# Transformer layer with two attention blocks and two mixture-of-experts feed-forward blocks

A Trainium2 kernel in raw Bass for eight cores, and a series of changes to it. Each change is traced through the code, then its result is given.

`build_nc` first records one instruction list per engine in `Rec`, with explicit semaphore waits and increments, and then plays the five lists inside one block. `emit_load` brings in constants and the residual `x`, fills the DRAM buffer `xs` with zeros and starts the bf16 weight casts. Each attention or feed-forward stage is preceded by `emit_ln`, in which VectorE normalises 16 token tiles, TensorE transposes them into PSUM and ScalarE copies them into `xn`. A feed-forward stage routes every token to four of 16 experts, scatters token rows into `xs` by the indices in `sli`, runs 80 blocks of 128 rows, stores them to `ys`, and gathers them back in `combine`. Within a stage the order comes from tokens (a semaphore and a count); between stages `barrier()` makes each engine drain the semaphores it owns and then wait on `ph`.

## The inputs

The reference program's inputs, by name, type and shape, before any split over the cores:

~~~text
L0_attn_a_x: float32 [8, 2048, 1024]
L0_attn_a_w_q: float32 [1024, 1024]
L0_attn_a_w_k: float32 [1024, 1024]
L0_attn_a_w_v: float32 [1024, 1024]
L0_attn_a_w_o: float32 [1024, 1024]
L0_attn_b_Wq: float32 [1024, 1024]
L0_attn_b_Wk: float32 [1024, 1024]
L0_attn_b_Wv: float32 [1024, 1024]
L0_attn_b_Wo: float32 [1024, 1024]
L0_ffn_router_w: float32 [16, 1024]
L0_ffn_correction_bias: float32 [16]
L0_ffn_gate_w: float32 [16, 1024, 256]
L0_ffn_up_w: float32 [16, 1024, 256]
L0_ffn_down_w: float32 [16, 256, 1024]
L0_ffn_shared_gate_w: float32 [2048, 1024]
L0_ffn_shared_up_w: float32 [2048, 1024]
L0_ffn_shared_down_w: float32 [1024, 2048]
~~~

## The kernel

This version passes the check below. Parts that the changes do not touch are left out, as marked.

~~~python
import numpy as np
import ml_dtypes
import concourse.bass as bass
import concourse.mybir as mybir
from concourse.bass_utils import run_bass_kernel_spmd
F32 = mybir.dt.float32
BF16 = mybir.dt.bfloat16
AF = mybir.ActivationFunctionType
ALU = mybir.AluOpType
AX = mybir.AxisListType
BF = ml_dtypes.bfloat16
S = 2048
H = 1024
CC = 8
NH = 16
DH = 64
QCA = 512
NT = 16
NB = 80
RW = 2
NQA = 4
QCB = 512
NQB = 4
NE = 16
WINDOW = 256
ENGS = ("t", "v", "s", "g", "y")
ALL_STAGES = ("ln1", "attn_a", "ln2", "ffn1", "ln3", "attn_b", "ln4", "ffn2")
class Rec:
    def __init__(self, nc):
        self.nc = nc
        self.prog = {e: [] for e in ENGS}
        self.cnt = {}
        self.lastwait = {e: {} for e in ENGS}
        self.sems = {}
        self.owner = {}
        self.nbar = 0
        self.pw = [None] * 8
        self.pr = [[] for _ in range(8)]
    def sem(self, name, owner=None):
        self.cnt[name] = 0
        self.owner[name] = owner
    def tok(self, name):
        return (name, self.cnt[name])
    def op(self, eng, fn, waits=(), inc=None, n=1):
        lw = self.lastwait[eng]
        real = []
        for w in waits:
            if w is None:
                continue
            s_, v = w
            if v > 0 and lw.get(s_, 0) < v:
                real.append((s_, v))
                lw[s_] = v
        out_tok = None
        if inc is not None:
            self.cnt[inc] += n
            out_tok = (inc, self.cnt[inc])
        sems = self.sems
        def play(e, real=real, fn=fn, inc=inc, n=n):
            for s_, v in real:
                e.wait_ge(sems[s_], v)
            inst = fn(e)
            if inc is not None:
                if inst is None:
                    e.nop().then_inc(sems[inc], n)
                else:
                    inst.then_inc(sems[inc], n)
        self.prog[eng].append(play)
        return out_tok
    def dma(self, eng, out, in_, sem, waits=()):
        return self.op(eng, lambda e, o=out, i=in_: e.dma_start(out=o, in_=i),
                       waits=waits, inc=sem, n=16)
    def mmw(self, bank, fn, waits=(), start=True, stop=True, nowait=False, noinc=False):
        ws = list(waits)
        if start and not nowait:
            ws += self.pr[bank]
        do_inc = (stop and not noinc) or noinc == "force"
        tok = self.op("t", fn, ws, inc="mm" if do_inc else None)
        if start:
            self.pr[bank] = []
        if stop:
            self.pw[bank] = tok
        return tok
    def takepr(self, bank):
        r = self.pr[bank]
        self.pr[bank] = []
        return list(r)
    def twait(self, waits):
        self.op("t", lambda e: None, waits=waits)
    def prd(self, eng, bank, fn, waits=(), inc=None):
        inc = inc or {"v": "vec", "s": "act"}[eng]
        tok = self.op(eng, fn, list(waits) + [self.pw[bank]], inc=inc)
        self.pr[bank].append(tok)
        return tok
    def prd2(self, eng, banks, fn, waits=(), inc=None):
        inc = inc or {"v": "vec", "s": "act"}[eng]
        tok = self.op(eng, fn, list(waits) + [self.pw[b] for b in banks], inc=inc)
        for b in banks:
            self.pr[b].append(tok)
        return tok
    def barrier(self):
        self.nbar += 1
        target = 5 * self.nbar
        for eng in ENGS:
            own = [(n, self.cnt[n]) for n, o in self.owner.items()
                   if o == eng and self.cnt[n] > 0]
            self.op(eng, lambda e: None, waits=own, inc="ph")
        for eng in ENGS:
            self.op(eng, lambda e: None, waits=[("ph", target)])
        return ("ph", target)
def _blocked(wt):
    c, f = wt.shape
    return np.ascontiguousarray(
        wt.reshape(c // 128, 128, f // 128, 128).transpose(2, 1, 0, 3))
def host_prep(ins):
# ... lines 116 to 154 left out
    d["cbias"] = np.ascontiguousarray(
        np.tile(np.asarray(ins["L0_ffn_correction_bias"]).astype(np.float32), (128, NE)))
# ... lines 157 to 189 left out
    cf[:, 0:16] = 128.0 * np.arange(16)
    cf[:, 16:16 + NB] = np.arange(NB)
    cf[:, 96] = np.arange(128)
    d["cf"] = cf
    return d
def build_nc(stages):
    nc = bass.Bass("TRN2", target_bir_lowering=False)
    ap = {}
    def din(name, shape, dtype=F32):
        ap[name] = nc.dram_tensor(name, list(shape), dtype, kind="ExternalInput").ap()
    AMATS = ("aqm", "akm", "aqr", "akr", "avT", "aoT", "bqT", "bkT", "bvT", "boT")
    din("xin", (NT, 128, H))
    for n in AMATS:
        din(n, (8, 128, 8, 128))
    din("sgsu", (16, 128, 2048))
    din("sd", (8, 128, 2048))
    din("wexp", (NE * 128, 6144))
    din("rwT", (128, 128))
    din("cbias", (128, 256))
    din("csA", (128, S), BF16)
    din("csB", (128, S), BF16)
    din("maska", (128, 4 * QCA), BF16)
    din("maskb", (128, 6 * QCB), BF16)
    din("cbf", (128, 256), BF16)
    din("cf", (128, 128))
    din("selab", (128, 256), BF16)
    yout = nc.dram_tensor("y", [NT, 128, H], F32, kind="ExternalOutput").ap()
    sc = {}
    scw = {}
    for n in AMATS:
        scw[n] = nc.dram_tensor(f"{n}_bf", [8, 128, 1024], BF16, kind="Internal").ap()
    sc["sgsu"] = nc.dram_tensor("sgsu_bf", [16, 128, 2048], BF16, kind="Internal").ap()
    sc["sd"] = nc.dram_tensor("sd_bf", [8, 128, 2048], BF16, kind="Internal").ap()
    sc["wexp"] = nc.dram_tensor("wexp_bf", [NE * 128, 6144], BF16, kind="Internal").ap()
    xs = nc.dram_tensor("xs", [NB * 128, H], BF16, kind="Internal").ap()
    ys = nc.dram_tensor("ys", [NB * 128, H], F32, kind="Internal").ap()
    sb = {}
    def sbt(name, shape, dtype, off=None):
        if off is None:
            sb[name] = nc.alloc_sbuf_tensor(name, list(shape), dtype)
        else:
            sb[name] = nc.alloc_sbuf_tensor_at(name, list(shape), dtype, offset=off)
        return sb[name]
    sbt("x", (128, NT * H), F32)
    sbt("xn", (128, CC * S), BF16)
    sbt("ones_bf", (128, 128), BF16)
    sbt("zt", (128, 512), BF16)
    sbt("eps_sb", (128, 1), F32)
    sbt("onesf", (128, 128), F32)
    sbt("cbf_sb", (128, 256), BF16)
    sbt("cf_sb", (128, 128), F32)
    sbt("lnst", (128, NT * 12), F32)
    sbt("lnmv", (128, NT * 2), F32)
    sbt("lnr", (128, NT), F32)
    ident = sb["cbf_sb"][:, 0:128]
    ltri = sb["cbf_sb"][:, 128:256]
    arena = nc.sbuf_base
    top = nc.sbuf_top
    A = [arena]
    ph_id = [0]
    def ar(name, shape, dtype, align=64):
        nbytes = int(np.prod(shape[1:])) * (2 if dtype == BF16 else 4)
        off = (A[0] + align - 1) // align * align
        assert off + nbytes <= top, f"SBUF arena overflow at {name}: {off+nbytes-top} over"
        A[0] = off + nbytes
        return sbt(f"{name}_{ph_id[0]}", shape, dtype, off=off)
    def ar_at(name, shape, dtype, off):
        return sbt(f"{name}_{ph_id[0]}", shape, dtype, off=off)
    T = [top]
    ar_offs = {}
    def ar_top(name, shape, dtype, align=64):
        nbytes = int(np.prod(shape[1:])) * (2 if dtype == BF16 else 4)
        off = (T[0] - nbytes) // align * align
        assert off >= A[0], (
            f"SBUF top-arena overflow at {name}: off={off} A={A[0]} short={A[0]-off}")
        T[0] = off
        ar_offs[name] = off
        return sbt(f"{name}_{ph_id[0]}", shape, dtype, off=off)
    def ar_reset():
        A[0] = arena
        T[0] = top
        ph_id[0] += 1
    PPf = [nc.alloc_psum_tensor(f"PP{i}", [128, 1024], F32) for i in range(4)]
    P = [PPf[i // 2][:, 512 * (i % 2):512 * (i % 2) + 512] for i in range(8)]
    k = Rec(nc)
    k.sem("mm", "t")
    k.sem("act", "s")
    k.sem("vec", "v")
    k.sem("ph", None)
    for s_ in ("dcst", "dst", "ebs0", "ebs1", "xst0", "xst1", "xst2", "yst0", "yst1",
               "sg0", "sg1", "dz"):
        k.sem(s_, "y")
    for i in range(NT):
        k.sem(f"dx{i}", "y")
    for i in range(4):
        k.sem(f"sd{i}", "y")
    for s_ in ("gcst", "fcs", "fce", "scat", "we0", "we1", "cg0", "cg1", "cg2", "cg3"):
        k.sem(s_, "g")
    for n in AMATS:
        k.sem(f"awc_{n}", "g")
    for i in range(12):
        k.sem(f"aw{i}", "y")
    for i in range(8):
        k.sem(f"wo{i}", "y")
    bound = {}
    cst_tok = [None]
    zero_tok = [None]
    xt = [None] * NT
    def emit_load():
        k.dma("y", sb["cbf_sb"][:], ap["cbf"], "dcst")
        cst_tok[0] = k.dma("y", sb["cf_sb"][:], ap["cf"], "dcst")
        for t in range(NT):
            xt[t] = k.dma("y", sb["x"][:, t * H:(t + 1) * H], ap["xin"][t], f"dx{t}")
        k.op("v", lambda e: e.memset(sb["ones_bf"][:], 1.0), inc="vec")
        k.op("v", lambda e: e.memset(sb["onesf"][:], 1.0), inc="vec")
        k.op("v", lambda e: e.memset(sb["eps_sb"][:], 1e-5), inc="vec")
        tz = k.op("v", lambda e: e.memset(sb["zt"][:], 0.0), inc="vec")
        for a_ in range(2):
            zero_tok[0] = k.dma("y", xs[:, 512 * a_:512 * a_ + 512].rearrange("(b p) c -> p b c", p=128),
                                sb["zt"][:].rearrange("p (b c) -> p b c", b=1).broadcast_to(
                                    (128, NB, 512)), "dz", waits=[tz])
        for n in AMATS:
            k.dma("g", scw[n], ap[n].rearrange("a p c j -> a p (c j)"), f"awc_{n}")
        k.dma("g", sc["sgsu"], ap["sgsu"], "fcs")
        k.dma("g", sc["sd"], ap["sd"], "fcs")
        for e2 in range(4):
            k.dma("g", sc["wexp"][512 * e2:512 * e2 + 512], ap["wexp"][512 * e2:512 * e2 + 512], "fce")
    def emit_ln(xn_tm, full):
        toks = {"tm": [], "fm": []}
        mv3 = sb["lnmv"][:].rearrange("p (t c) -> p t c", c=2)
        agg = []
        rst = []
        cp = [None, None]
        eps_tok = k.tok("vec")
        def stats(t):
            s1 = k.op("v", lambda e: e.bn_stats(
                sb["lnst"][:, t * 12:t * 12 + 6], sb["x"][:, t * H:t * H + 512]),
                waits=[xt[t]], inc="vec")
            s2 = k.op("v", lambda e: e.bn_stats(
                sb["lnst"][:, t * 12 + 6:t * 12 + 12], sb["x"][:, t * H + 512:t * H + 1024]),
                waits=[xt[t]], inc="vec")
            return k.op("v", lambda e: e.bn_aggr(
                sb["lnmv"][:, 2 * t:2 * t + 2], sb["lnst"][:, t * 12:t * 12 + 12]),
                waits=[s1, s2], inc="vec")
        def rstd(g):
            r = sb["lnr"][:, 4 * g:4 * g + 4]
            a1 = k.op("s", lambda e: e.activation(
                r, mv3[:, 4 * g:4 * g + 4, 1], AF.Ln, bias=sb["eps_sb"][:, 0:1]),
                waits=[agg[4 * g + 3], eps_tok], inc="act")
            return k.op("s", lambda e: e.activation(r, r, AF.Exp, scale=-0.5),
                        waits=[a1], inc="act")
        for g in range(4):
            for t in range(4 * g, 4 * g + 4):
                agg.append(stats(t))
            rst.append(rstd(g))
        for t in range(NT):
            sl = t if full else t % 2
            dst = xn_tm[:, sl * H:(sl + 1) * H]
            tn = k.op("v", lambda e, t=t, dst=dst: e.tensor_scalar(
                dst, sb["x"][:, t * H:(t + 1) * H],
                sb["lnmv"][:, 2 * t:2 * t + 1], sb["lnr"][:, t:t + 1],
                ALU.subtract, ALU.mult),
                waits=[rst[t // 4], None if full else cp[t % 2]], inc="vec")
            toks["tm"].append(tn)
            bnk = 4 + t % 2
            pT = P[bnk].bitcast(BF16)
            for cc in range(CC):
                tt_ = k.mmw(bnk, lambda e, cc=cc, pT=pT, dst=dst: e.transpose(
                    pT[:, cc * 128:cc * 128 + 128], dst[:, cc * 128:cc * 128 + 128], ident),
                    waits=[tn, cst_tok[0]], start=(cc == 0), stop=(cc == CC - 1))
            cp[t % 2] = tt_
            fm = sb["xn"][:].rearrange("p (c s) -> p c s", c=CC)[:, :, t * 128:t * 128 + 128]
            toks["fm"].append(k.prd("s", bnk, lambda e, fm=fm, pT=pT: e.copy(
                fm, pT.rearrange("p (c s) -> p c s", c=CC))))
        return toks
    def attn_alloc_preload(mode):
        a = mode == "a"
        pre = {"a": a}
        pre["csA"] = ar("csA", (128, S), BF16) if a else None
        pre["csB"] = ar("csB", (128, S), BF16) if a else None
        pre["mask"] = ar("maska", (128, 4 * QCA), BF16) if a else ar("maskb", (128, 6 * QCB), BF16)
        pre["Qh"] = ar("Qh", (128, 2 * S), BF16)
        pre["Kh"] = ar("Kh", (128, 2 * S), BF16)
        pre["VT"] = ar("VT", (128, 2 * 16 * 130), BF16)
        pre["zv"] = ar("zv", (128, 132), BF16)
        pre["selAB"] = ar("selAB", (128, 256), BF16)
        pre["aout"] = ar("aout", (128, CC * S), BF16)
        nsl = 6 if a else 4
        nqk = nsl - 2
        pre["nqk"] = nqk
        pre["wsl"] = [ar(f"w{i}", (128, 1024), BF16) for i in range(2 * nqk + 1)]
        pre["qsq"] = ar("qsq", (128, 2 * QCA), BF16)
        pre["ksq"] = ar("ksq", (128, 2 * QCA), BF16)
        pre["nacc"] = ar("nacc", (1, 32), F32)
        pre["nred"] = ar("nred", (1, 16), F32)
        pre["bias_sb"] = ar("bias_sb", (128, 2), F32)
        if a:
            k.dma("y", pre["csA"][:], ap["csA"], "dcst")
            k.dma("y", pre["csB"][:], ap["csB"], "dcst")
            k.dma("y", pre["mask"][:], ap["maska"], "dcst")
        else:
            k.dma("y", pre["mask"][:], ap["maskb"], "dcst")
        tok = k.dma("y", pre["selAB"][:], ap["selab"], "dcst")
        pre["cst_tok"] = tok
        pre["selAB_tok"] = tok
        pre["xtmp"] = pre["aout"]
        mats = (["aqm", "aqr", "akm", "akr", "avT", "aoT"] if a
                else ["bqT", "bkT", "bvT", "boT"])
        pre["mats"] = mats
        nm = 4 if a else 2
        pre["nm"] = nm
        def cast_tok(n):
            return (f"awc_{n}", 16)
        pre["cast_tok"] = cast_tok
        wtok = {}
        wfree = {}
        pre["wtok"] = wtok
        pre["wfree"] = wfree
        def loadw(mi, c):
            slot = (c % 2) * nqk + mi if mi < nm else 2 * nqk
            t = k.dma("y", pre["wsl"][slot][:], scw[mats[mi]][c], f"aw{slot}",
                      waits=[wfree.get(slot), cast_tok(mats[mi])])
            wtok[(mi, c)] = (t, slot)
        pre["loadw"] = loadw
        for mi in range(nm + 1):
            loadw(mi, 0)
        for mi in range(nm):
            loadw(mi, 1)
        return pre
    def emit_attn(pre):
        a = pre["a"]
        QC = QCA if a else QCB
        NQ = NQA if a else NQB
        LAG = 2
# ... lines 424 to 445 left out
        wtok, wfree, loadw = pre["wtok"], pre["wfree"], pre["loadw"]
        last_xn = k.tok("vec")
        last_ln_act = k.tok("act")
        vz1 = k.op("v", lambda e: e.memset(
            VTF[:].rearrange("p (t c) -> p t c", c=130)[:, :, 64:65], 1.0), inc="vec")
        vz2 = k.op("v", lambda e: e.memset(
            VTF[:].rearrange("p (t c) -> p t c", c=130)[:, :, 129:130], 1.0), inc="vec")
        vz3 = k.op("v", lambda e: e.memset(zv[:, 0:64], 0.0), inc="vec")
        vz4 = k.op("v", lambda e: e.memset(zv[:, 64:65], 1.0), inc="vec")
        vz5 = k.op("v", lambda e: e.memset(zv[:, 65:131], 0.0), inc="vec")
        vz6 = k.op("v", lambda e: e.memset(zv[:, 131:132], 1.0), inc="vec")
        zv_tok = vz6
        chunk_info = {}
# ... lines 459 to 462 left out
        def bg_units(c):
# ... lines 464 to 466 left out
            VT = VTF[:, par * 2080:(par + 1) * 2080]
# ... lines 468 to 471 left out
            def u_proj(qc, pair):
                def f():
# ... lines 474 to 481 left out
                    for ccx in range(CC):
                        tk = k.mmw(6, lambda e, ccx=ccx, q0=q0, wb0=wb0:
                                   e.matmul(P[6][:], wb0[:, ccx * 128:ccx * 128 + 128],
                                            sb["xn"][:, ccx * S + q0:ccx * S + q0 + QCA],
                                            start=(ccx == 0), stop=(ccx == CC - 1)),
                                   start=(ccx == 0), stop=(ccx == CC - 1), nowait=True)
                    wfree[sl0] = tk
                    dstQ = (QhF if pair == 0 else KhF)[:, (c % 2) * S:(c % 2) * S + S]
                    if a:
                        wt1, sl1 = wtok[(mi0 + 1, c)]
                        wb1 = wsl[sl1]
                        for ccx in range(CC):
                            tk = k.mmw(7, lambda e, ccx=ccx, q0=q0, wb1=wb1:
                                       e.matmul(P[7][:], wb1[:, ccx * 128:ccx * 128 + 128],
                                                sb["xn"][:, ccx * S + q0:ccx * S + q0 + QCA],
                                                start=(ccx == 0), stop=(ccx == CC - 1)),
                                       start=(ccx == 0), stop=(ccx == CC - 1), nowait=True)
# ... lines 499 to 504 left out
                        tq = k.op("v", lambda e, q0=q0, dstQ=dstQ: e.tensor_add(
                            dstQ[:, q0:q0 + QCA], rp1[:], rp2[:]), waits=[t1, t2], inc="vec")
                        rope_prev[0] = tq
                    else:
# ... lines 509 to 544 left out
            def u_bias():
                def f():
# ... lines 547 to 549 left out
                    for hh in range(2):
                        rr1 = k.op("v", lambda e, hh=hh: e.tensor_reduce(
                            nred[0:1, bpar + 3 * hh:bpar + 3 * hh + 1],
                            nacc[0:1, npar + 8 * hh:npar + 8 * hh + 4], AX.X, ALU.max),
                            waits=[rprev], inc="vec")
                        rr2 = k.op("v", lambda e, hh=hh: e.tensor_reduce(
                            nred[0:1, bpar + 3 * hh + 1:bpar + 3 * hh + 2],
                            nacc[0:1, npar + 8 * hh + 4:npar + 8 * hh + 8], AX.X, ALU.max),
                            waits=[rr1], inc="vec")
                        rprev = k.op("v", lambda e, hh=hh: e.tensor_add(
                            nred[0:1, bpar + 3 * hh + 2:bpar + 3 * hh + 3],
                            nred[0:1, bpar + 3 * hh:bpar + 3 * hh + 1],
                            nred[0:1, bpar + 3 * hh + 1:bpar + 3 * hh + 2]),
                            waits=[rr2], inc="vec")
                    rmx = k.op("v", lambda e: e.tensor_tensor(
                        nred[0:1, bpar + 6:bpar + 7], nred[0:1, bpar + 2:bpar + 3],
                        nred[0:1, bpar + 5:bpar + 6], ALU.max), waits=[rprev], inc="vec")
                    rng = k.op("v", lambda e: e.tensor_scalar_mul(
                        nred[0:1, bpar + 7:bpar + 8], nred[0:1, bpar + 6:bpar + 7],
                        -1.0 / 16.0), waits=[rmx], inc="vec")
                    k.twait(k.takepr(7) + [rng])
                    tb = k.mmw(7, lambda e: e.matmul(
# ... lines 572 to 578 left out
            def u_vt(tt):
                def f():
# ... lines 581 to 583 left out
                    for ccx in range(CC):
                        k.mmw(bnk, lambda e, tt=tt, ccx=ccx, bnk=bnk:
                              e.matmul(P[bnk][:, 0:128],
                                       sb["xn"][:, ccx * S + tt * 128:ccx * S + tt * 128 + 128],
                                       wsl[slot_v][:, ccx * 128:ccx * 128 + 128],
                                       start=(ccx == 0), stop=(ccx == CC - 1)),
# ... lines 590 to 616 left out
        def load_wo(js, tok):
            for j in js:
                wo_tok[j] = k.dma("y", wo_t[j], scw[mats[nw]][j], f"wo{j}",
                                  waits=[tok, pre["cast_tok"](mats[nw])])
        dv_toks = [None, None]
        pending_div = [None]
        for c in range(CC):
# ... lines 624 to 626 left out
            VT = VTF[:, par * 2080:(par + 1) * 2080]
# ... lines 628 to 641 left out
            def run_bg(n=1):
                for _ in range(n):
                    if bgq:
                        bgq.pop(0)()
            econs = {}
            emcons = {}
            for qc in range(NQ):
# ... lines 649 to 708 left out
                def emit_dpv(j, qc=qc, kts=kts, pv_lo=pv_lo, pv_hi=pv_hi,
                             state=state, pv_cnt=pv_cnt, d_cnt=d_cnt,
                             VT=VT, vt_done=vt_done):
# ... lines 712 to 785 left out
                    def _recipa(e):
                        with nc.allow_low_precision(reason="bf16 inv-denominator, margin-checked"):
                            return e.reciprocal(dinv[64:66, 0:QC], P[4][64:66, 0:QC])
# ... lines 789 to 845 left out
    def ffn_alloc():
# ... lines 847 to 860 left out
        for i, n in enumerate(names):
            f[n] = ar_at(n, (128, 256), F32, wo + 1024 * i)
        f["big"] = ar_at("big", (128, NB * 16), F32, wo + 10240)
        o = wo + 10240 + NB * 64
        for n in ("gs", "gct", "gtm", "gm", "s1", "s2", "s3"):
            f[n] = ar_at(n, (128, 64), F32, o)
# ... lines 867 to 870 left out
        for i, n in enumerate(("eb", "ws")):
            f[n] = ar_at(n, (128, NB), F32, o + 320 + 4 * NB * i)
        f["slf"] = ar_at("slf", (128, 64), F32, o + 320 + 8 * NB)
        f["mkb"] = ar_at("mkb", (128, 256), BF16, o + 320 + 8 * NB + 256)
        assert o + 320 + 8 * NB + 768 <= A[0]
        f["cbias"] = ar("cbias", (128, 256), F32)
        f["rw"] = ar("rw", (128, 128), BF16)
        f["sli"] = ar("sli", (128, 64), mybir.dt.int32)
        f["w4"] = ar("w4", (128, 64), F32)
        f["wi"] = ar("wi", (128, NB), mybir.dt.int32)
        f["sil"] = [ar(f"sil{i}", (128, QCA), BF16) for i in range(2)]
        f["sib"] = [ar(f"sib{i}", (128, 256), BF16) for i in range(2)]
        f["tcb"] = k.dma("y", f["cbias"][:], ap["cbias"], "dcst")
        f["trw"] = k.dma("g", f["rw"][:], ap["rwT"], "gcst")
        f["tsg"] = {}
        f["sgfree"] = [None, None]
        return f
    def emit_ffn(f, ln):
        xn = sb["xn"]
        cast_s = ("fcs", k.cnt["fcs"])
        cast_e = ("fce", k.cnt["fce"])
        def load_sg(i):
            f["tsg"][i] = k.dma("y", f["sgb"][i % 2][:], sc["sgsu"][i % 16], f"sg{i % 2}",
                                waits=[cast_s, f["sgfree"][i % 2]])
        load_sg(0)
        load_sg(1)
        for t in range(NT):
            for cc in range(CC):
                k.mmw(7, lambda e, t=t, cc=cc: e.matmul(
                    P[7][:, t * 16:t * 16 + 16],
                    xn[:, cc * S + t * 128:cc * S + t * 128 + 128],
                    f["rw"][:, cc * 16:cc * 16 + 16],
                    start=(cc == 0), stop=(cc == CC - 1)),
                    waits=[f["trw"], ln["fm"][t]], start=(cc == 0), stop=(cc == CC - 1))
        tsc = k.prd("s", 7, lambda e: e.activation(f["scT"][:], P[7][:, 0:256], AF.Sigmoid))
        bg = []
        st = {"v": tsc}
        def vop(fn, waits=(), eng="v"):
            def go():
                st["v"] = k.op("v", fn, waits=[st["v"]] + [w() if callable(w) else w for w in waits],
                               inc="vec")
            bg.append(go)
        def re(apx):
            return apx.rearrange("p (t e) -> p t e", e=16)
        def bc(apx, shape, axis):
            pat = {1: "p (b a) -> p b a", 2: "p (a b) -> p a b"}[axis]
            return apx.rearrange(pat, b=1).broadcast_to(shape)
        TT = lambda o, a, b, op: (lambda e: e.tensor_tensor(o, a, b, op))
        sb4 = f["sbT"][:].rearrange("p (t g j) -> p t g j", g=4, j=4)
        def g4v(n):
            return f[n][:].rearrange("p (t g) -> p t g", g=4)
# ... lines 922 to 955 left out
        def counts():
            k.mmw(7, lambda e: e.matmul(P[7][:, 0:256], ltri, f["mkb"][:], start=True, stop=True),
                  waits=[st["v"], cst_tok[0]])
            k.mmw(7, lambda e: e.matmul(P[7][:, 256:512], sb["ones_bf"][:], f["mkb"][:],
                                        start=True, stop=True), nowait=True)
            st["v"] = k.prd("v", 7, lambda e: e.tensor_copy(f["c1"][:], P[7][:, 256:512]),
                            waits=[st["v"]])
            st["v"] = k.prd("v", 7, lambda e: e.tensor_copy(f["slm"][:], P[7][:, 0:256]),
                            waits=[st["v"]])
        bg.append(counts)
        vop(TT(f["ctm"][:], f["scT"][:], f["msk"][:], ALU.mult))
# ... lines 967 to 971 left out
        for i, s_ in enumerate((1, 2, 4, 8)):
            dst = ("c2", "msk")[i % 2]
            a_, o_ = f[src][:], f[dst][:]
            vop(TT(o_[:, 16 * s_:256], a_[:, 16 * s_:256], a_[:, 0:256 - 16 * s_], ALU.add))
            vop(lambda e, o_=o_, a_=a_, s_=s_: e.tensor_copy(o_[:, 0:16 * s_], a_[:, 0:16 * s_]))
            src = dst
        vop(TT(f["slm"][:], f["slm"][:], f["msk"][:], ALU.add))
# ... lines 979 to 984 left out
        for i, s_ in enumerate((1, 2, 4, 8)):
            dst = ("be2", "be")[i % 2]
            a_, o_ = f[src][:], f[dst][:]
            vop(TT(o_[:, s_:16], a_[:, s_:16], a_[:, 0:16 - s_], ALU.add))
            vop(lambda e, o_=o_, a_=a_, s_=s_: e.tensor_copy(o_[:, 0:s_], a_[:, 0:s_]))
            src = dst
        vop(TT(f["bs"][:], f["be"][:], f["te"][:], ALU.subtract))
        vop(lambda e: e.tensor_scalar_mul(f["bs"][:], f["bs"][:], 128.0))
        vop(TT(re(f["slm"][:]), re(f["slm"][:]), bc(f["bs"][:], (128, 16, 16), 1), ALU.add))
        b80 = f["big"][:].rearrange("p (b e) -> p b e", e=16)
        vop(TT(b80, bc(f["be"][:], (128, NB, 16), 1), bc(sb["cf_sb"][:, 16:16 + NB], (128, NB, 16), 2),
               ALU.is_le))
        vop(lambda e: e.tensor_reduce(f["eb"][:], b80, AX.X, ALU.add))
        vop(lambda e: e.memset(f["ws"][:, 0:RW], 0.0))
        vop(TT(f["ws"][:, RW:NB], f["eb"][:, RW:NB], f["eb"][:, 0:NB - RW], ALU.is_equal))
        vop(lambda e: e.tensor_scalar_mul(f["ws"][:], f["ws"][:], 32.0))
        vop(TT(f["eb"][:], f["eb"][:], f["ws"][:], ALU.add))
        vop(lambda e: e.tensor_scalar(f["wi"][:], f["eb"][:], 128.0, sb["cf_sb"][:, 96:97],
                                      ALU.mult, ALU.add))
        eqr, slr, ctr = re(f["eq"][:]), re(f["slm"][:]), re(f["ctm"][:])
        slf = f["slf"][:].rearrange("p (t k) -> p t k", k=4)
        w4 = f["w4"][:].rearrange("p (t k) -> p t k", k=4)
        for kk in range(4):
            vop(lambda e, kk=kk: e.tensor_single_scalar(f["eq"][:], f["cnt"][:], float(kk), ALU.is_equal))
            vop(TT(f["ctm"][:], f["eq"][:], f["slm"][:], ALU.mult))
            vop(lambda e, kk=kk: e.tensor_reduce(slf[:, :, kk], ctr, AX.X, ALU.add))
            vop(TT(f["ctm"][:], f["eq"][:], f["cb"][:], ALU.mult))
            vop(lambda e, kk=kk: e.tensor_reduce(w4[:, :, kk], ctr, AX.X, ALU.add))
        vop(lambda e: e.tensor_copy(f["sli"][:], f["slf"][:]))
        wtok = {}
        wdone = {}
        def row_bound(e):
            if "r" not in bound:
                bound["r"] = e.to_reg(NE * 128 - 1)
            return bound["r"]
        def load_w(b):
            wtok[b] = k.op("g", lambda e, b=b: e.indirect_dma_start(
                f["w"][b % RW][:], None, sc["wexp"],
                bass.IndirectOffsetOnAxis(f["wi"][:, b:b + 1], 0),
                bounds_check=row_bound(e), oob_is_err=False),
                waits=[wdone.get(b - RW), st["v"], cast_e], inc=f"we{b % RW}", n=16)
        scat = {}
        def scatter():
            for t in range(NT):
                for kk in range(4):
                    scat["tok"] = k.op("g", lambda e, t=t, kk=kk: e.indirect_dma_start(
                        xs, bass.IndirectOffsetOnAxis(f["sli"][:, 4 * t + kk:4 * t + kk + 1], 0),
                        f["U"][:, t * H:(t + 1) * H], None),
                        waits=[st["v"], ln["tm"][t], zero_tok[0]], inc="scat", n=16)
            for b in range(RW):
                load_w(b)
        bg.append(scatter)
        def run_bg(n):
            for _ in range(n):
                if bg:
                    bg.pop(0)()
        sil_free = [None, None]
        hh_tok = {}
        hh_free = [None]
        rot = [0]
        def shared_units(h, banks):
            units = []
            nb = len(banks)
            def unit(hc, q, gu, i):
                def go():
                    n = 16 * h + hc
                    bnk = banks[rot[0] % nb]
                    rot[0] += 1
                    q0 = (2 * h + q) * QCA
                    for cc in range(CC):
                        tk = k.mmw(bnk, lambda e, cc=cc: e.matmul(
                            P[bnk], f["sgb"][n % 2][:, gu * 1024 + cc * 128:gu * 1024 + cc * 128 + 128],
                            xn[:, cc * S + q0:cc * S + q0 + QCA],
                            start=(cc == 0), stop=(cc == CC - 1)),
                            waits=[f["tsg"][n]] + [ln["fm"][4 * (2 * h + q) + j] for j in range(4)],
                            start=(cc == 0), stop=(cc == CC - 1))
                    s_ = (2 * hc + q) % 2
                    if gu == 0:
                        sil_free[s_] = k.prd("s", bnk, lambda e: e.activation(
                            f["sil"][s_][:], P[bnk], AF.Silu), waits=[sil_free[s_]])
                    else:
                        sil_free[s_] = k.prd("v", bnk, lambda e: e.tensor_mul(
                            f["hh"][:, hc * 1024 + q * QCA:hc * 1024 + q * QCA + QCA],
                            f["sil"][s_][:], P[bnk]), waits=[sil_free[s_], hh_free[0]])
                        hh_tok[(hc, q)] = sil_free[s_]
                        if q == 1:
                            f["sgfree"][n % 2] = tk
                            if n + 2 < 32:
# ... lines 1073 to 1082 left out
        def load_sd(fh, wait):
            return [k.dma("y", f["sdb"][:, j * 2048:(j + 1) * 2048], sc["sd"][fh * 4 + j], f"sd{j}",
                          waits=[cast_s, sd_free[j], wait]) for j in range(4)]
        def down_half(h, banks, first_wait, after):
# ... lines 1087 to 1111 left out
        run_bg(len(bg))
        down_half(0, [0, 1, 2, 3], scat["tok"], lambda: None)
        units = shared_units(1, [0, 1, 2])
        n_units = len(units)
        xtok = {}
        adone = {}
        def load_xs(b):
            xtok[b] = k.op("y", lambda e, b=b: e.dma_start_transpose(
                f["xsT"][b % 3][:].rearrange("p (c s) -> p c s", c=CC),
                xs[b * 128:(b + 1) * 128, :]),
                waits=[scat["tok"], adone.get(b - 3)], inc=f"xst{b % 3}", n=16)
        hb_tok, hT_tok, hb_free, hT_free, sib_free = {}, {}, {}, {}, {}
        yst_tok = {}
# ... lines 1125 to 1139 left out
        def stage_b(b):
            pT = P[5].bitcast(BF16)
            for j in range(2):
                hb_free[b] = k.mmw(5, lambda e, j=j: e.transpose(
                    pT[:, j * 128:j * 128 + 128], f["hb"][b % 2][:, j * 128:j * 128 + 128], ident),
                    waits=[hb_tok[b]], start=(j == 0), stop=(j == 1))
            hT_tok[b] = k.prd("s", 5, lambda e: e.copy(f["hT"][b % 2][:], pT[:, 0:256]),
                              waits=[hT_free.get(b - 2)])
        def stage_c(b):
# ... lines 1149 to 1158 left out
            ty = k.prd2("v", (6, 7), lambda e: e.tensor_copy(f["yst"][b % 2][:], PPf[3][:]),
                        waits=[yst_tok.get(b - 2)])
            yst_tok[b] = k.dma("y", ys[b * 128:(b + 1) * 128, :], f["yst"][b % 2][:], f"yst{b % 2}",
                               waits=[ty])
            if b + RW < NB:
                load_w(b + RW)
        load_xs(0)
        load_xs(1)
        for b in range(NB + 1):
            if b >= 1:
                stage_b(b - 1)
            if b < NB:
                stage_a(b)
                if b + 2 < NB:
                    load_xs(b + 2)
            while units and (n_units - len(units)) * NB < (b + 1) * n_units:
                units.pop(0)()
            if b >= 1:
# ... lines 1177 to 1180 left out
        def combine(t, kk):
            def go():
# ... lines 1183 to 1185 left out
                tg = k.op("g", lambda e: e.indirect_dma_start(
                    f["cg"][i][:], None, ys, bass.IndirectOffsetOnAxis(f["sli"][:, col:col + 1], 0)),
                    waits=[yst_tok[NB - 1], yst_tok[NB - 2], cg_free[i], wdone[NB - 1]],
                    inc=f"cg{i}", n=16)
                xa = sb["x"][:, t * H:(t + 1) * H]
                xt[t] = k.op("v", lambda e: e.scalar_tensor_tensor(
                    xa, f["cg"][i][:], f["w4"][:, col:col + 1], xa, ALU.mult, ALU.add),
                    waits=[tg, xt[t]], inc="vec")
                cg_free[i] = xt[t]
            return go
# ... lines 1196 to 1198 left out
        def after():
            for _ in range(4):
                if comb:
                    comb.pop(0)()
# ... lines 1203 to 1205 left out
    def emit_store():
        for t in range(NT):
            k.dma("y", yout[t], sb["x"][:, t * H:(t + 1) * H], "dst", waits=[xt[t]])
        k.op("y", lambda e: None, waits=[("dst", 16 * NT)])
    emit_load()
    for st_ in stages:
        if st_.startswith("ln"):
            continue
        ar_reset()
# ... lines 1215 to 1218 left out
        else:
            f = ffn_alloc()
            ln = emit_ln(f["U"], True)
            emit_ffn(f, ln)
        k.barrier()
    emit_store()
    for name in list(k.cnt):
        k.sems[name] = nc.alloc_semaphore(name)
    with nc.Block() as block:
        @block.tensor
        def _(e):
            for f in k.prog["t"]:
                f(e)
        @block.vector
        def _(e):
            for f in k.prog["v"]:
                f(e)
        @block.scalar
        def _(e):
            for f in k.prog["s"]:
                f(e)
        @block.gpsimd
        def _(e):
            for f in k.prog["g"]:
                f(e)
        @block.sync
        def _(e):
            for f in k.prog["y"]:
                f(e)
    return nc
def kernel(**inputs):
    return _run(inputs, list(ALL_STAGES))
def _run(inputs, stages, cores=None):
    hp = host_prep(inputs)
    x = np.asarray(inputs["L0_attn_a_x"])
    B = x.shape[0]
# ... lines 1255 to 1268 left out
~~~

## The check

Each version is built for the chip and then run in the instruction-level simulator with its race detector on. The run must end, and the outputs must be finite and agree with the reference within bounds. A version can fail by a data race (a PSUM bank conflict among them), a semaphore race, a deadlock, NaN or inf, wrong values, a read of memory that it has not written, or a refusal by the build. The simulator fills memory that was never written with NaN and refuses most reads of bytes that still belong to an earlier tile.

## Change 1, to the kernel above

This one passes the check and is taken as given; a later change starts from it.

~~~diff
--- before.py
+++ after.py
@@ -1030,7 +1030,7 @@
                     scat["tok"] = k.op("g", lambda e, t=t, kk=kk: e.indirect_dma_start(
                         xs, bass.IndirectOffsetOnAxis(f["sli"][:, 4 * t + kk:4 * t + kk + 1], 0),
                         f["U"][:, t * H:(t + 1) * H], None),
-                        waits=[st["v"], ln["tm"][t], zero_tok[0]], inc="scat", n=16)
+                        waits=[st["v"], ln["tm"][t]], inc="scat", n=16)
             for b in range(RW):
                 load_w(b)
         bg.append(scatter)
~~~

## Change 2, to the kernel above

~~~diff
--- before.py
+++ after.py
@@ -303,11 +303,10 @@
         k.op("v", lambda e: e.memset(sb["ones_bf"][:], 1.0), inc="vec")
         k.op("v", lambda e: e.memset(sb["onesf"][:], 1.0), inc="vec")
         k.op("v", lambda e: e.memset(sb["eps_sb"][:], 1e-5), inc="vec")
-        tz = k.op("v", lambda e: e.memset(sb["zt"][:], 0.0), inc="vec")
-        for a_ in range(2):
-            zero_tok[0] = k.dma("y", xs[:, 512 * a_:512 * a_ + 512].rearrange("(b p) c -> p b c", p=128),
-                                sb["zt"][:].rearrange("p (b c) -> p b c", b=1).broadcast_to(
-                                    (128, NB, 512)), "dz", waits=[tz])
+        tz = k.op("v", lambda e: e.memset(sb["xn"][:, 0:H], 0.0), inc="vec")
+        zero_tok[0] = k.dma("y", xs.rearrange("(b p) c -> p b c", p=128),
+                            sb["xn"][:, 0:H].rearrange("p (b c) -> p b c", b=1).broadcast_to(
+                                (128, NB, H)), "dz", waits=[tz])
         for n in AMATS:
             k.dma("g", scw[n], ap[n].rearrange("a p c j -> a p (c j)"), f"awc_{n}")
         k.dma("g", sc["sgsu"], ap["sgsu"], "fcs")
@@ -360,7 +359,7 @@
             cp[t % 2] = tt_
             fm = sb["xn"][:].rearrange("p (c s) -> p c s", c=CC)[:, :, t * 128:t * 128 + 128]
             toks["fm"].append(k.prd("s", bnk, lambda e, fm=fm, pT=pT: e.copy(
-                fm, pT.rearrange("p (c s) -> p c s", c=CC))))
+                fm, pT.rearrange("p (c s) -> p c s", c=CC)), waits=[zero_tok[0]]))
         return toks
     def attn_alloc_preload(mode):
         a = mode == "a"
~~~

The change fills `xs` by one DMA from a zeroed slice of `xn` instead of two from `zt`, and makes the ScalarE copies in `emit_ln` wait for `zero_tok[0]`. Two things are to be checked: whether every write to `xn[:, 0:H]` after the memset waits until that DMA has read it, and whether the single DMA covers all of `xs` and brings `dz` to the awaited count.

`fm` views `xn` as 8 chunks of 2048 columns and takes columns `t * 128` to `t * 128 + 128` of each. Chunk 0 of tiles 0 to 7 is therefore exactly `xn[:, 0:H]`, the 1024 columns that the DMA reads. All these copies run on ScalarE and carry `waits=[zero_tok[0]]`. `emit_load()` runs before the stages, so the token is `("dz", 16)`. `Rec.op` emits that wait on the first copy and drops it on later ones through `lastwait`; the later copies stand behind it in ScalarE's list. The DMA waits for `tz`, so a finished DMA also implies a finished memset. The copies overwrite only bytes already read.

The target view is (128, 80, 1024), which is all 10240 rows of `xs` at full width, and the source is broadcast to the same shape in the same dtype. With 128 partitions over 16 engines, each engine moves 8 × 80 = 640 runs, far under the 65,535 limit. One DMA adds 16 to `dz`, the count that the copies and `scatter()` await.

Verdict: it passes the check.

Result: the version passed the check.

## Change 3, on top of change 1

~~~diff
--- before.py
+++ after.py
@@ -233,7 +233,6 @@
     sbt("x", (128, NT * H), F32)
     sbt("xn", (128, CC * S), BF16)
     sbt("ones_bf", (128, 128), BF16)
-    sbt("zt", (128, 512), BF16)
     sbt("eps_sb", (128, 1), F32)
     sbt("onesf", (128, 128), F32)
     sbt("cbf_sb", (128, 256), BF16)
@@ -277,7 +276,7 @@
     k.sem("vec", "v")
     k.sem("ph", None)
     for s_ in ("dcst", "dst", "ebs0", "ebs1", "xst0", "xst1", "xst2", "yst0", "yst1",
-               "sg0", "sg1", "dz"):
+               "sg0", "sg1"):
         k.sem(s_, "y")
     for i in range(NT):
         k.sem(f"dx{i}", "y")
@@ -293,7 +292,6 @@
         k.sem(f"wo{i}", "y")
     bound = {}
     cst_tok = [None]
-    zero_tok = [None]
     xt = [None] * NT
     def emit_load():
         k.dma("y", sb["cbf_sb"][:], ap["cbf"], "dcst")
@@ -303,11 +301,6 @@
         k.op("v", lambda e: e.memset(sb["ones_bf"][:], 1.0), inc="vec")
         k.op("v", lambda e: e.memset(sb["onesf"][:], 1.0), inc="vec")
         k.op("v", lambda e: e.memset(sb["eps_sb"][:], 1e-5), inc="vec")
-        tz = k.op("v", lambda e: e.memset(sb["zt"][:], 0.0), inc="vec")
-        for a_ in range(2):
-            zero_tok[0] = k.dma("y", xs[:, 512 * a_:512 * a_ + 512].rearrange("(b p) c -> p b c", p=128),
-                                sb["zt"][:].rearrange("p (b c) -> p b c", b=1).broadcast_to(
-                                    (128, NB, 512)), "dz", waits=[tz])
         for n in AMATS:
             k.dma("g", scw[n], ap[n].rearrange("a p c j -> a p (c j)"), f"awc_{n}")
         k.dma("g", sc["sgsu"], ap["sgsu"], "fcs")
~~~

The change deletes the zero fill of `xs`, together with `zt`, the `dz` semaphore and `zero_tok`. Two things are to be checked: whether every row of `xs` that `load_xs` reads has been written before by `scatter()`, and whether the contents of block rows to which no token is scattered stay out of the rows of `ys` that `combine` gathers.

`xs` has `NB * 128` = 10240 rows. `scatter()` loops over 16 tiles and 4 choices, 64 DMAs in all, and each takes 128 row indices from one column of `f["sli"]`. That is at most 64 × 128 = 8192 distinct rows. On the reading side the two opening calls and `load_xs(b + 2)` inside the block loop cover `b` from 0 to 79, and each call transposes the whole of `xs[b * 128:(b + 1) * 128, :]`, so all 10240 rows are read. At least 2048 of them have no writer in `ffn1`, because the deleted DMAs were what wrote the padding rows. The wait on `scat["tok"]` orders reads behind the scatter, but cannot give a value to a row that the scatter never names.

`combine` indexes `ys` by a column of the same `f["sli"]`, so it gathers scattered slots and not padding. That comes too late: the simulator holds NaN in unwritten memory, and the first `load_xs` of a block with padding already reads NaN from `xs`.

Verdict: it produces NaN or inf.

Result: the version produced NaN or inf.

~~~text
NonfiniteError: xs has 23552 nan elements, 17.96875%
~~~

## Change 4, on top of change 2

This one passes the check and is taken as given; later changes start from it.

~~~diff
--- before.py
+++ after.py
@@ -233,7 +233,6 @@
     sbt("x", (128, NT * H), F32)
     sbt("xn", (128, CC * S), BF16)
     sbt("ones_bf", (128, 128), BF16)
-    sbt("zt", (128, 512), BF16)
     sbt("eps_sb", (128, 1), F32)
     sbt("onesf", (128, 128), F32)
     sbt("cbf_sb", (128, 256), BF16)
~~~

## Change 5, on top of change 4

~~~diff
--- before.py
+++ after.py
@@ -1028,7 +1028,7 @@
                     scat["tok"] = k.op("g", lambda e, t=t, kk=kk: e.indirect_dma_start(
                         xs, bass.IndirectOffsetOnAxis(f["sli"][:, 4 * t + kk:4 * t + kk + 1], 0),
                         f["U"][:, t * H:(t + 1) * H], None),
-                        waits=[st["v"], ln["tm"][t], zero_tok[0]], inc="scat", n=16)
+                        waits=[st["v"], ln["tm"][t]], inc="scat", n=16)
             for b in range(RW):
                 load_w(b)
         bg.append(scatter)
~~~

The change removes `zero_tok[0]` from the waits of the `scatter()` DMAs, while the ScalarE copies in `emit_ln` keep theirs. Two things are to be checked: whether the zero fill of `xs` has completed before the first `scatter()` through `barrier()` or the chain behind `st["v"]`, and whether the wait on `dz` kept in `emit_ln` still protects the part of `xn` that the fill reads.

In the version it starts from, one DMA fills `xs`, so `dz` ends at 16 and belongs to Sync. `attn_a` is the first recorded stage of `ALL_STAGES` and closes with `k.barrier()`: Sync waits for `("dz", 16)`, then adds to `ph`, and GpSimd passes only at `("ph", 5)`, which needs all five engines. `scatter()` sits in `ffn1`, behind that point on GpSimd's list. The chain behind `st["v"]` gives the order a second time: it starts at `tsc`, whose matmuls wait for `ln["fm"][t]`, tokens of ScalarE copies that follow ScalarE's own wait on `dz`. Zeros land before any row is scattered.

The fill reads `xn[:, 0:H]`. ScalarE's copies for tiles 0 to 7 write those 1024 columns as chunk 0 of `fm`, and they still carry `waits=[zero_tok[0]]`. The first copy holds ScalarE until 16, and the others follow it in the same list. The edited line concerns GpSimd only, so this protection is untouched.

Verdict: it passes the check.

Result: the version passed the check.
